# A change to a kernel

A Trainium2 kernel in raw Bass for eight cores. Each change is traced through the code before it is run; then its result is given, and at the end why.

## The inputs

The reference program's inputs, by name, type and shape, before any split over the cores:

~~~text
x: float32 [16, 56, 56, 384]
L0_conv_w_h: float32 [384, 384]
L0_conv_b_h: float32 [384]
L0_conv_w_c: float32 [384, 384]
L0_conv_b_c: float32 [384]
L0_conv_w_r1: float32 [384, 96]
L0_conv_b_r1: float32 [96]
L0_conv_w_r2: float32 [96, 1152]
L0_conv_b_r2: float32 [1152]
L0_conv_w_p: float32 [384, 384]
L0_conv_b_p: float32 [384]
~~~

## The kernel

This version passes the check below. Parts that the changes do not touch are left out, as marked.

~~~python
import numpy as np
import concourse.bass as bass
from concourse import mybir
from contextlib import ExitStack
WINDOW_W, WINDOW_C = 5, 20
LOW, HIGH = WINDOW_C // 2, WINDOW_C - WINDOW_C // 2 - 1
SHIFT_PERIOD = 8
SHIFTS = (-2, -1, 0, 1, 2, 1, 0, -1)
MOVED = tuple(r for r in range(SHIFT_PERIOD) if SHIFTS[r])
STILL = tuple(r for r in range(SHIFT_PERIOD) if not SHIFTS[r])
GROUPS = 32
EPS = 1e-5
TINY = 2.0 ** -63
P = 128
CORES = 8
ERF_TOP = (-2.72614225801306e-10, 2.77068142495902e-08, -2.10102402082508e-06, -5.69250639462346e-05,
           -7.34990630326855e-04, -2.95459980854025e-03, -1.60960333262415e-02)
ERF_LOW = (0.0, 0.0, -1.45660718464996e-05, -2.13374055278905e-04, -1.68282697438203e-03,
           -7.37332916720468e-03, -1.42647390514189e-02)
def geometry(shape):
    B, H, W, C = shape
    g = dict(B=B, H=H, W=W, C=C, KT=C // P, NPX=H * W, ROWS=8)
    g["PITCH"] = W + 2
    g["CHUNKS"] = H // g["ROWS"]
    g["CPX"] = g["ROWS"] * W
    return g
def edge_rows(C):
    KT, rows, at = C // P, [], 0
    for k in range(KT - 1):
        rows.append((k, P - LOW, LOW, at))
        at += LOW
    for k in range(1, KT):
        rows.append((k, 0, HIGH, at))
        at += HIGH
    return rows, at
def channel_slabs(C):
    KT, each = C // P, P // SHIFT_PERIOD
    def block(t, r):
        return [t * P + q * SHIFT_PERIOD + r for q in range(each)]
    last = [block(KT - 1, r) for r in MOVED]
    more = SHIFT_PERIOD - len(MOVED)
    slabs = [sum([block(t, r) for r in MOVED] + last[more * t:more * (t + 1)], []) for t in range(KT - 1)]
    rest = sum(last[more * (KT - 1):], [])
    return slabs, rest, [c for c in range(C) if c % SHIFT_PERIOD in STILL]
def constant_blob(g):
    C, KT, W, H = g["C"], g["KT"], g["W"], g["H"]
    blobs, at = ([], []), {}
    def put(name, a, blob=0):
        full = np.zeros((P, a.shape[1]), np.float32)
        full[:a.shape[0]] = a
        n = sum(b.shape[1] for b in blobs[blob])
        blobs[blob].append(full)
        at[name] = (n, n + a.shape[1])
# ... lines 54 to 61 left out
    slabs, rest, _ = channel_slabs(C)
# ... lines 63 to 70 left out
    rows, _ = edge_rows(C)
# ... lines 72 to 83 left out
    lost = np.stack([s <= -1, s <= -2, s >= 2, s >= 1], 1).astype(np.float64)
# ... lines 85 to 87 left out
    consts, ones = (np.concatenate(b, 1) for b in blobs)
    ones = np.ascontiguousarray(ones).view(np.uint16)[:, 1::2]
    return [np.ascontiguousarray(consts), np.ascontiguousarray(ones).view(np.float32)], at
class Steps:
    def __init__(self, eng, sem, per_image, image):
        self.eng, self.sem, self.per, self.base, self.k = eng, sem, per_image, per_image * image, 0
    def __call__(self, ins):
        self.k += 1
        ins.then_inc(self.sem, 1)
    def settle(self):
        self.eng.wait_ge(self.sem, self.base + self.k)
    def then(self, ins):
        self(ins)
        self.settle()
    def end(self):
        assert self.k == self.per, (self.k, self.per)
def build(nc, g, at, xT, whT, whsT, wcT, w_p, w_r1, w_r2, b_h, b_c, b_p, b_r1, b_r2, blob, ones, outT):
    f32, f16, bf16 = mybir.dt.float32, mybir.dt.float16, mybir.dt.bfloat16
    ALU, ACT, AX = mybir.AluOpType, mybir.ActivationFunctionType, mybir.AxisListType
    B, H, W, C, KT, NPX = (g[k] for k in ("B", "H", "W", "C", "KT", "NPX"))
    ROWS, CHUNKS, CPX, PITCH = (g[k] for k in ("ROWS", "CHUNKS", "CPX", "PITCH"))
    assert B == 2
    CQ = w_r1.shape[1]
    BANK = 512
    HALO = 2 * W
    SLAB = ROWS * PITCH
    LEAD = WINDOW_W
    WS = 64.0
    GM = KT * CHUNKS
    NF = 2 * KT
    SLOT = (0, 1, 2, 0, 1, 2, 1)
    SLOTS = 3
    USES = [SLOT.count(s) for s in range(SLOTS)]
    slabs, rest, still = channel_slabs(C)
    FULL, REST = len(slabs), len(rest)
    REST_K = 3 * REST
    NH = FULL * P + REST_K
    EACH = P // SHIFT_PERIOD
    STILL_AT, STILL_STEP = STILL[0], STILL[1] - STILL[0]
    XG0, XG1, XH, XA = 14, 13, 14, 11
    READS = (6, 5, 4, 0, 1, 2, 3)
    STAGED = (4, 5, 6)
    AHEAD = 2
    EDGES, EDGE_N = edge_rows(C)
    LOWROW = P // 2
    EDGE_K = LOWROW + EDGE_N
# ... lines 134 to 136 left out
    with ctx:
        def sb(name, shape, dt=f32):
            return ctx.enter_context(nc.sbuf_tensor(name, shape, dt))
        def sem(name):
            return ctx.enter_context(nc.semaphore(name))
        cst = sb("cst", [P, blob.shape[1]])
        one16 = sb("one16", [P, 2 * ones.shape[1]], bf16)
# ... lines 144 to 146 left out
        wc = sb("wc", [P, KT, C])
        wcg = sb("wcg", [P, KT, C])
        r_h = sb("r_h", [P, KT, CQ])
        r_c = sb("r_c", [P, KT, CQ])
        cols = sb("cols", [P, 3, KT])
# ... lines 152 to 165 left out
        low = sb("low", [P, 2, 2, KT, SLAB], bf16)
# ... lines 167 to 170 left out
        first_x = [xin[:, c, :, :] for c in range(2)]
# ... lines 172 to 202 left out
        gA = sb("gA", [P, KT])
        gB = sb("gB", [P, KT])
        u = sb("u", [P, KT])
        u16 = sb("u16", [P, KT, 2], f16)
        u2 = sb("u2", [P, KT])
        bsum = sb("bsum", [P, KT])
        yb = sb("yb", [P, KT])
        lost = sb("lost", [P, KT])
        bias2 = sb("bias2", [P, KT])
        tinyc = sb("tinyc", [P, 1])
        ps_m = [ctx.enter_context(nc.psum_tensor(f"ps_m{s}", [P, BANK], f32)) for s in range(2)]
        ps_num = [ctx.enter_context(nc.psum_tensor(f"ps_num{s}", [P, BANK], f32)) for s in range(KT)]
        ps_den = [ctx.enter_context(nc.psum_tensor(f"ps_den{s}", [P, BANK], f32)) for s in range(2)]
        ps_p = ctx.enter_context(nc.psum_tensor("ps_p", [P, BANK], f32))
# ... lines 217 to 219 left out
        S_N, E_N = 2 * KT * SLAB, 2 * SLAB
        XG_N = 2 * KT * (LEAD + SLAB)
        second = [spare[:, 4 * S_N + e * XG_N:4 * S_N + (e + 1) * XG_N].bitcast(f32).rearrange("p (t n) -> p t n", t=KT)
                  for e in range(2)]
        def rows_buffer(done):
            return second if done >= CHUNKS and (done - CHUNKS) % 2 == 0 else (xg, xq)
        def rows_last(done):
            if done == CHUNKS:
                return 0
            return done if done < CHUNKS else done - 1
# ... lines 230 to 235 left out
        def buffer(done):
            return buffers[done % 2 if done < CHUNKS else (2, 3, 1, 0)[(done - CHUNKS) % 4]]
        def last_use(done):
            return max((d for d in range(done) if buffer(d)[0] is buffer(done)[0]), default=None)
        def lent(t, start, n, parts=P):
            return x1T[0:parts, t, start:start + n]
        def by_tile(a):
            return a.rearrange("p (t n) -> p t n", t=KT)
# ... lines 244 to 246 left out
        def k(name, parts=P):
            a, b = at[name]
            return cst[0:parts, a:b]
        def k16(name):
            a, b = at[name]
            return one16[:, a:b]
# ... lines 253 to 259 left out
        def rows_of(a, lead):
            return a[:, lead:lead + SLAB].rearrange("p (r w) -> p r w", w=PITCH)[:, :, 0:W]
        def all_rows(t):
            return t[:, :, LEAD:LEAD + SLAB].rearrange("p t (r w) -> p t r w", w=PITCH)[:, :, :, 0:W]
        def high(a):
            return a.bitcast(bf16).rearrange("p (n h) -> p n h", h=2)[:, :, 1]
        def windows(a):
            return a.rearrange("p (r w) -> p r w", w=PITCH)[:, :, WINDOW_W // 2:WINDOW_W // 2 + W]
        def shifted(eng, slot, times):
            eng.wait_ge(s_sh[slot], 16 * len(MOVES) * times)
            eng.wait_ge(s_shr[slot], 16 * len(REST_MOVES) * times)
        def folded(c):
            return (REST_K if c == FULL else P), (KT + c if c < KT else c - KT)
        def staged(img, d):
            return img > 0 and d in STAGED
        def x_chunk(img, d, part):
            if staged(img, d):
                return stg[:, STAGED.index(d), :, part, :]
            return hl[:, :, part, HALO + d * CPX:HALO + (d + 1) * CPX]
        def x_loaded(img, c):
            return xin[:, c % 2, :, :] if img else first_x[c]
        def x1_all(img, c):
            if img and c < AHEAD:
                return xin[:, c, :, :]
            a = (c - AHEAD if img else c) * CPX
            return x1T[:, :, a:a + CPX]
        def x1_chunk(img, kt, c):
            return x1_all(img, c)[:, kt, :]
        s_const = sem("const_loaded")
        s_w = sem("branch_weights_loaded")
        s_wc = sem("w_c_loaded")
        s_ws = sem("w_h_in_slab_order_loaded")
        s_w2 = sem("w_r2_loaded")
        s_wp = sem("w_p_loaded")
        s_bias = sem("biases_loaded")
        s_one = sem("zeros_and_ones_loaded")
        s_zero = sem("zeros_written")
        s_sR = sem("setup_products")
        s_rw = sem("mean_path_weights_written")
        s_sRc = sem("setup_products_copied")
        s_whi = sem("weights_high_written")
        s_wlo = sem("weights_low_written")
        s_x0 = [sem(f"first_x_loaded{c}") for c in range(CHUNKS)]
        s_x = [sem(f"x_loaded{s}") for s in range(2)]
        s_wsc = sem("weights_scaled")
        s_pl = sem("first_x_low_written")
        s_hi = sem("x_high_written")
        s_pf = sem("x_low_and_stats_written")
        s_sh = [sem(f"shifted_loaded{s}") for s in range(SLOTS)]
        s_shr = [sem(f"shifted_rest_loaded{s}") for s in range(SLOTS)]
        s_pad = sem("pads_written")
        s_c0 = sem("x_stat_steps")
# ... lines 312 to 364 left out
        s_out = sem("out_written")
        s_last = sem("last_out_stored")
        s_st = [sem(f"out_stored{b}") for b in range(2)]
        def wait(eng, s, value):
            if value > 0:
                eng.wait_ge(s, value)
        ROUND_READ = ("read:0 read:1 read:2 read:3 read:4 read:5 read:6 moments0 lost norm0 hidden gate bias",)
        ROUND_FOLD = ("fold:0 fold:1 fold:2 fold:3 fold:4 fold:5",)
        ROUND_FIRST = (
            "project:0.0 keep:0.0 read:0 project:0.1 keep:0.1 project:0.2 keep:0.2 read:1",
            "project:1.0 keep:1.0 read:2 project:1.1 keep:1.1 project:1.2 keep:1.2",
            "project:2.0 keep:2.0 read:3 project:2.1 keep:2.1 project:2.2 keep:2.2",
            "project:3.0 keep:3.0 read:4 project:3.1 keep:3.1 read:5 project:3.2 keep:3.2",
            "project:4.0 keep:4.0 read:6 project:4.1 keep:4.1 moments0 lost project:4.2 keep:4.2",
# ... lines 379 to 381 left out
        ROUND_BOTH = (
# ... lines 383 to 388 left out
        LEFT = CHUNKS - 1
        ROUND_LAST = (
# ... lines 391 to 395 left out
        BY_CHUNK = ("norm", "window", "energy", "edge", "tile")
        def items(words, i):
            for word in " ".join(words).split():
                word, _, img = word.partition("@")
                what, _, at_ = word.partition(":")
                c, _, n = at_.partition(".")
                c, n = int(c or 0), int(n or 0)
                if what not in BY_CHUNK or c < CHUNKS:
                    yield (what, c, n), int(img or i)
        def rounds(do):
            for words, i in ((ROUND_READ, -1), (ROUND_FOLD, 0), (ROUND_FIRST, 0), (ROUND_BOTH, 1), (ROUND_LAST, 2)):
                for it, img in items(words, i):
                    do(it, img)
        PARTED = [(wr2, wr16[:, 0, :], wr16[:, 1, :]), (wp_in, wp16[:, :, 0, :], wp16[:, :, 1, :])]
        EARLY = 2
        BY_ACT = 1
        BY_POOL = (0, 1, 2, 4, 5, 6)
        block = ctx.enter_context(nc.Block())
        def shift(eng, i, c, moves, ready):
            same = [d for d in range(CHUNKS) if SLOT[d] == SLOT[c]]
            prev = [d for d in same if d < c]
            if prev:
                eng.wait_ge(s_mm, GM * i + KT * (prev[-1] + 1))
            elif i:
                eng.wait_ge(s_mm, GM * (i - 1) + KT * (same[-1] + 1))
            for place, row, parts, tiles, src_parts in moves:
                a = HALO + c * CPX - SHIFTS[place] * W
                eng.dma_start(sh[row:row + EACH, SLOT[c], parts, 2:2 + CPX],
                              hl[place:P:SHIFT_PERIOD, tiles, src_parts, a:a + CPX]).then_inc(ready[SLOT[c]], 16)
        MOVES, REST_MOVES = [], []
        for j, place in enumerate(MOVED):
# ... lines 427 to 432 left out
                    REST_MOVES.append((place, copy * REST + more * EACH, 2 * FULL, FULL, part))
        def shifts(eng, what, c, n, i, moves, ready):
            if what == "moments0" and i < 0:
                eng.wait_ge(s_pf, CHUNKS)
                eng.wait_ge(s_pl, len(BY_POOL))
                shift(eng, 0, 1, moves, ready)
            elif what == "hidden":
                eng.wait_ge(s_pad, i + 2)
                shift(eng, i + 1, 0, moves, ready)
                if i < 0:
                    shift(eng, 0, 2, moves, ready)
            elif what == "shift":
                eng.wait_ge(s_pf, CHUNKS * (i + 2))
                shift(eng, i + 1, c, moves, ready)
            elif what == "staged":
                shift(eng, i, 1, moves, ready)
            elif what == "project" and n == KT - 1:
                for d in [d for d in range(c + 1, CHUNKS) if SLOT[d] == SLOT[c]][:1]:
                    if i:
                        eng.wait_ge(s_stc, 16 * len(STAGED))
                    shift(eng, i, d, moves, ready)
        @block.sync
        def _(sp):
            def load_x(c):
                sp.dma_start(first_x[c], x_v[0, READS[c]]).then_inc(s_x0[c], 16)
            def load_w(dst, src, ready):
                sp.dma_start(dst, src.rearrange("(t p) n -> p t n", p=P)).then_inc(ready, 16)
            for c in range(4):
                load_x(c)
            load_w(wh_in, whT, s_w)
            load_w(wr1, w_r1, s_w)
            for c in range(4, CHUNKS):
                load_x(c)
            sp.dma_start(cst[:, :], blob).then_inc(s_const, 16)
            sp.dma_start(one16[:, :].bitcast(f32), ones).then_inc(s_one, 16)
            load_w(wc[:, :, :], wcT, s_wc)
            for n, b in enumerate((b_h, b_c, b_p)):
                sp.dma_start(cols[:, n, :], b.rearrange("(t p) -> p t", p=P),
                             allow_slow_non_contiguous=True).then_inc(s_bias, 16)
            sp.dma_start(br1[:, :], b_r1.rearrange("(p o) -> p o", o=1),
                         allow_slow_non_contiguous=True).then_inc(s_bias, 16)
            sp.dma_start(wr2, w_r2).then_inc(s_w2, 16)
            sp.dma_start(br2[:, :, :], b_r2.rearrange("(t p s) -> p t s", p=P, s=3)).then_inc(s_bias, 16)
            load_w(wp_in, w_p, s_wp)
            load_w(wh[:, :, :], whsT, s_ws)
            def do(it, i):
                what, c, n = it
                if what == "read" and i >= 0 and c + 2 < CHUNKS:
                    img = i + 1
                    sp.wait_ge(s_pf, CHUNKS * img + c + 1)
                    sp.dma_start(xin[:, c % 2, :, :], x_v[img, READS[c + 2]]).then_inc(s_x[c % 2], 16)
                elif what == "fold" and i == 0 and c == NF - 1:
                    sp.wait_ge(s_f, NF)
                    for r in range(2):
                        sp.dma_start(xin[:, r, :, :], x_v[1, READS[r]]).then_inc(s_x[r], 16)
                elif what == "staged":
                    sp.wait_ge(s_mm, GM * i)
                    for m, d in enumerate(STAGED):
                        a = HALO + d * CPX
                        sp.dma_start(hl[:, :, :, a:a + CPX], stg[:, m, :, :, :]).then_inc(s_stc, 16)
                elif what == "energy":
                    done = CHUNKS * (i - 1) + c
                    if i == B:
                        sp.wait_ge(s_zero, 4 + 2 + 2)
                    wait(sp, s_el, done - 1)
                    sp.wait_ge(s_sq, done + 1)
                    sp.wait_ge(s_tap, done + 1)
                    for kt, first, count, row in EDGES:
                        sp.dma_start(buffer(done)[2][row:row + count, :, :],
                                     buffer(done)[0][first:first + count, :, kt, :]).then_inc(s_e[done % 2], 16)
                elif what == "tile" and CHUNKS * (i - 1) + c == CHUNKS * B - 1:
                    sp.wait_ge(s_out, KT * (CHUNKS * B - 1) + n + 1)
                    sp.dma_start(out_v[i - 1, c][:, n, :], x1_chunk(i - 1, n, c)).then_inc(s_last, 16)
                elif what == "tile" and n == KT - 1:
                    done = CHUNKS * (i - 1) + c
                    sp.wait_ge(s_out, KT * (done + 1))
                    sp.dma_start(out_v[i - 1, c], x1_all(i - 1, c)).then_inc(s_st[done % 2], 16)
                shifts(sp, what, c, n, i, MOVES, s_sh)
# ... lines 511 to 514 left out
        def rows_free(eng, done):
            wait(eng, s_q, rows_last(done))
            wait(eng, s_s, KT * rows_last(done))
            if done == CHUNKS:
                eng.wait_ge(s_zero, 4 + 2 + 2)
        def rows_ready(eng, done, kt):
            last = done - CHUNKS
            if done == 0:
                eng.wait_ge(s_xp, kt + 1)
            elif last < 0:
                eng.wait_ge(s_xg, KT * (done - 1) + kt + 1)
            elif kt < BY_ACT:
                eng.wait_ge(s_xg, KT * (CHUNKS - 1) + BY_ACT * last + kt + 1)
            else:
                eng.wait_ge(s_xp, KT + (KT - BY_ACT) * last + kt - BY_ACT + 1)
        def normalise(ops, i, c, tiles, ready):
            done = CHUNKS * (i - 1) + c
            for kt in tiles:
                ops.tensor_scalar(rows_of(rows_buffer(done)[0][:, kt], LEAD),
                                  x1_chunk(i - 1, kt, c).rearrange("p (r w) -> p r w", w=W),
                                  rs1[:, kt:kt + 1], nb1[:, kt:kt + 1], ALU.mult, ALU.add).then_inc(ready, 1)
        @block.gpsimd
        def _(pool):
# ... lines 538 to 541 left out
            def do(it, i):
                what, c, n = it
                if what == "energy" and i < B:
                    done = CHUNKS * (i - 1) + c
                    S = buffer(done)[0]
                    for q, final in ((0, s_sq), (1, s_tap)):
                        pool.wait_ge(final, done + 1)
                        flat = S[:, q, :, :].rearrange("p t n -> p (t n)")
                        nc.gpsimd.tensor_tensor(buffer(done)[1][:, q, :, :].rearrange("p t n -> p (t n)"), flat,
                                                high(flat), ALU.subtract).then_inc(s_lo, 1)
                elif what == "moments1" and i == B:
                    pool.wait_ge(s_mm, GM * B)
                    for free in [*second, *(ed for _, _, ed in buffers[2:])]:
                        nc.gpsimd.memset(free, 0.0).then_inc(s_zero, 1)
                elif what == "norm":
                    pool.wait_ge(s_c1, XG1 * i)
                    rows_free(pool, CHUNKS * (i - 1) + c)
                    normalise(nc.gpsimd, i, c, range(BY_ACT if i == B else 0, KT), s_xp)
                elif what == "tile" and i == B:
                    m = KT * (CHUNKS * (i - 1) + c) + n
                    pool.wait_ge(s_rat, m + 1)
                    pool.wait_ge(s_out, m)
                    x1 = x1_chunk(i - 1, n, c)
                    nc.gpsimd.tensor_tensor(x1, x1, rec[:, m % 2, :], ALU.add).then_inc(s_out, 1)
                elif what == "read" and i < 0:
                    if c in BY_POOL:
                        pool.wait_ge(s_hi, c + 1)
                        nc.gpsimd.tensor_tensor(x_chunk(0, READS[c], 1), first_x[c], x_chunk(0, READS[c], 0),
                                                ALU.subtract).then_inc(s_pl, 1)
                elif what == "norm0" and i < 0:
                    for n, (src, hi, lo) in enumerate(PARTED):
                        pool.wait_ge(s_wsc, n + 1)
                        pool.wait_ge(s_whi, n + 1)
                        nc.gpsimd.tensor_tensor(lo, src, hi, ALU.subtract).then_inc(s_wlo, 1)
                shifts(pool, what, c, n, i, REST_MOVES, s_shr)
            rounds(do)
        def rstd_start(act, s_v, s_l, s_r, var, lnv, rs, i):
            act.wait_ge(s_v, i + 1)
            nc.scalar.activation(lnv[:, :], var[:, :], ACT.Ln).then_inc(s_l, 1)
            act.wait_ge(s_l, i + 1)
            nc.scalar.activation(rs[:, :], lnv[:, :], ACT.Exp, scale=-0.5).then_inc(s_r, 1)
        @block.scalar
        def _(act):
            nc.scalar.preload_act_table_set("natural_log_exp_and_others")
            def part_high(n):
                src, hi, _ = PARTED[n]
                nc.scalar.activation(hi, src, ACT.Copy, scale=WS).then_inc(s_whi, 1)
            def part_scale(n):
                src, _, _ = PARTED[n]
                nc.scalar.activation(src, src, ACT.Copy, scale=WS).then_inc(s_wsc, 1)
            def branch(s, dst, f):
                act.wait_ge(s_sR, s + 1)
                nc.scalar.activation(dst[:, :, :], by_tile(ps_num[s][:, 0:KT * CQ]), ACT.Copy,
                                     scale=f).then_inc(s_rw, 1)
            def do(it, i):
                what, c, n = it
                if what == "norm0":
                    img = i + 1
                    rstd_start(act, s_v0, s_l0, s_r0, var0, lnv0, rs0, img)
                    if img == 0:
                        branch(1, r_c, 1.0)
                    act.wait_ge(s_padv, img + 1)
                    if img:
                        act.wait_ge(s_mm, GM * i + KT)
                        for s in range(SLOTS):
                            shifted(act, s, USES[s] * img)
                    for kt in range(KT):
# ... lines 609 to 611 left out
                    nc.scalar.copy(sh[:, 0, 0:2 * FULL, 1:2],
                                   padv[:, KT:KT + FULL, :].rearrange("p t k -> p (t k)").unsqueeze(2))
                    for a, b, part in ((0, 2 * REST, 0), (2 * REST, REST_K, 1)):
                        ins = nc.scalar.copy(sh[a:b, 0, 2 * FULL, 1:2], padv[a:b, KT + FULL, part:part + 1])
                    ins.then_inc(s_pad, 1)
                    if img == 0:
                        for n, loaded in enumerate((s_w2, s_wp)):
                            act.wait_ge(loaded, 16)
                            part_high(n)
                            part_scale(n)
                elif what == "norm1":
                    rstd_start(act, s_v1, s_l1, s_r1, var1, lnv1, rs1, i - 1)
                elif what == "gate":
                    act.wait_ge(s_am, i + 2)
                    nc.scalar.activation(al[:, :, :], al[:, :, :], ACT.Exp).then_inc(s_ae, 1)
                    act.wait_ge(s_g, i + 2)
                    act.wait_ge(s_pf, CHUNKS * (i + 2))
                    act.wait_ge(s_ws, 16)
                    act.wait_ge(s_wc, 16)
                    for kt in range(KT):
                        nc.scalar.activation(gated_h[:, kt, 0, :], wh[:, kt, 0:NH], ACT.Copy,
                                             scale=gA[:, kt:kt + 1]).then_inc(s_gh, 1)
                    for kt in range(KT):
                        nc.scalar.activation(wcg[:, kt, :], wc[:, kt, :], ACT.Copy,
                                             scale=gB[:, kt:kt + 1]).then_inc(s_gc, 1)
                    for kt in range(KT):
                        act.wait_ge(s_gz, KT * (i + 1) + kt + 1)
                        nc.scalar.copy(gated_c[:, kt, 0, :], wcg[:, kt, :]).then_inc(s_gh, 1)
                elif what == "fold":
# ... lines 641 to 645 left out
                    nc.scalar.activation(w16[0:n, i, c, 0, :], fold_ps[c % len(fold_ps)][0:n, 0:C], ACT.Copy,
                                         scale=rsw[0:n, q:q + 1]).then_inc(s_fh, 1)
                elif what == "read":
                    img, d = i + 1, READS[c]
                    if img:
                        act.wait_ge(s_x[c % 2], 16 * (c // 2 + 1))
                    else:
                        act.wait_ge(s_x0[c], 16)
                    if img and c == 0:
                        act.wait_ge(s_pl, len(BY_POOL))
                        act.wait_ge(s_pf, CHUNKS)
                    if img and not staged(img, d):
                        act.wait_ge(s_mm, GM * i + KT * (d + 1))
                        for e in ((0, 1) if d == 0 else (d + 1,)):
                            nth = sum(1 for f in range(e) if SLOT[f] == SLOT[e])
                            shifted(act, SLOT[e], (USES[SLOT[e]] * i + nth + 1))
                    nc.scalar.copy(x_chunk(img, d, 0), x_loaded(img, c)).then_inc(s_hi, 1)
                    if i < 0 and c == CHUNKS - 1:
                        branch(0, r_h, 2.0)
                elif what == "keep":
                    m = KT * c + n
                    act.wait_ge(s_mm, GM * i + m + 1)
                    if c == 0:
                        act.wait_ge(s_yb, KT * i + n + 1)
                    if n == 0 and i and c >= AHEAD:
                        act.wait_ge(s_st[(c - AHEAD) % 2], 16 * ((c - AHEAD) // 2 + 1))
                    a = 1 if c == 0 else 0
                    nc.scalar.activation(x1_chunk(i, n, c), ps_m[m % 2][:, a:a + CPX], ACT.Identity, bias=yb[:, n:n + 1],
                                         scale=1.0 / WS).then_inc(s_me, 1)
                elif what == "norm" and i == B:
                    act.wait_ge(s_c1, XG1 * B)
                    done = CHUNKS * (i - 1) + c
                    rows_free(act, done)
                    for kt in range(BY_ACT):
                        nc.scalar.activation(rows_of(rows_buffer(done)[0][:, kt], LEAD),
                                             x1_chunk(i - 1, kt, c).rearrange("p (r w) -> p r w", w=W), ACT.Identity,
                                             bias=nb1[:, kt:kt + 1], scale=rs1[:, kt:kt + 1]).then_inc(s_xg, 1)
                elif what == "window":
                    done = CHUNKS * (i - 1) + c
# ... lines 685 to 689 left out
                elif what == "energy":
                    done = CHUNKS * (i - 1) + c
                    act.wait_ge(s_s, KT * (done + 1))
                    S = buffer(done)[0][:, 0, :, :]
# ... lines 694 to 705 left out
        def newton(step, var, rs, tmp):
            step.then(nc.vector.tensor_tensor(tmp[:, :], rs[:, :], rs[:, :], ALU.mult))
            step.then(nc.vector.scalar_tensor_tensor(tmp[:, :], var[:, :], -0.5, tmp[:, :], ALU.mult, ALU.mult))
            step.then(nc.vector.scalar_tensor_tensor(rs[:, :], tmp[:, :], 1.5, rs[:, :], ALU.add, ALU.mult))
        @block.vector
        def _(dve):
            chains = {}
            def bias_sum():
                dve.wait_ge(s_bias, 16 * 5)
                nc.vector.tensor_scalar(bias2[:, :], cols[:, 0, :], 2.0, None, ALU.mult).then_inc(s_sRc, 1)
                dve.wait_ge(s_sRc, 1)
                nc.vector.tensor_tensor(bias2[:, :], bias2[:, :], cols[:, 1, :], ALU.add).then_inc(s_sRc, 1)
            def setup():
                dve.wait_ge(s_sR, 3)
                nc.vector.tensor_tensor(hconst[:, :], hc_ps, br1[:, :], ALU.add).then_inc(s_sRc, 1)
                dve.wait_ge(s_sRc, 3)
            def in_parts(step, mp):
                halves = high(mp[:, :, :, :].rearrange("p t k s -> p (t k s)")).rearrange(
                    "p (t k s) -> p t k s", k=3, s=2)
                step.then(nc.vector.tensor_tensor(mp[:, :, 1, :], mp[:, :, 0, :], halves[:, :, 0, :], ALU.subtract))
                return nc.vector.tensor_tensor(mp[:, :, 2, :], mp[:, :, 1, :], halves[:, :, 1, :], ALU.subtract)
            def joined(step, gs, ps):
                step.then(nc.vector.tensor_reduce(gs[:, :, :], ps.rearrange("p m (k s) -> p m s k", s=2), AX.X,
                                                  ALU.add))
                step.then(nc.vector.tensor_scalar(gs[:, :, :], gs[:, :, :], GROUPS / C, None, ALU.mult))
            def moments(step, st, mp, tmp):
                for kt in range(KT):
                    ins = nc.vector.bn_aggr(mp[:, kt, 0, :], st[:, kt, :, :].rearrange("p c s -> p (c s)"))
                step.then(ins)
                step.then(nc.vector.tensor_tensor(tmp[:, 0:KT], mp[:, :, 0, 0], mp[:, :, 0, 0], ALU.mult))
                step.then(nc.vector.tensor_tensor(mp[:, :, 0, 1], mp[:, :, 0, 1], tmp[:, 0:KT], ALU.add))
            def do(it, i):
                what, c, n = it
                if what == "read":
# ... lines 740 to 742 left out
                    for kt in range(KT):
                        ins = nc.vector.bn_stats(st0[:, kt, d, :], src[:, kt, :])
                    if d in (0, CHUNKS - 1):
                        e, a = (0, 0) if d == 0 else (2, CPX - 2 * W)
                        ins = nc.vector.tensor_reduce(rows[:, :, e:e + 2], src[:, :, a:a + 2 * W].rearrange(
                            "p t (r w) -> p t r w", w=W), AX.X, ALU.add)
                    if img or c not in BY_POOL:
                        dve.wait_ge(s_hi, m + 1)
                        ins = nc.vector.tensor_tensor(x_chunk(img, d, 1), src, x_chunk(img, d, 0), ALU.subtract)
                    ins.then_inc(s_pf, 1)
                elif what == "lost":
                    img = i + 1
                    step = chains["x"]
                    dve.wait_ge(s_const, 16)
                    dve.wait_ge(s_pf, CHUNKS * img + max(READS.index(0), READS.index(CHUNKS - 1)) + 1)
                    step.then(nc.vector.tensor_tensor(
                        rows[:, :, :], rows[:, :, :], k("lost").unsqueeze(1).to_broadcast([P, KT, 4]), ALU.mult))
# ... lines 760 to 797 left out
                elif what == "hidden":
# ... lines 799 to 817 left out
                    step.then(nc.vector.scalar_tensor_tensor(gel[:, :], hp[:, 4:5], 1.0, hp[:, 0:1], ALU.add, ALU.mult))
                    nc.vector.tensor_tensor(gel16[:, 1:2], gel[:, :], gel16[:, 0:1], ALU.subtract).then_inc(s_gel, 1)
                    step.end()
                elif what == "gate":
# ... lines 822 to 827 left out
                    nc.vector.tensor_tensor(al[:, :, :], al[:, :, :], mx[:, :].unsqueeze(2).to_broadcast([P, KT, 3]),
                                            ALU.subtract).then_inc(s_am, 1)
                    dve.wait_ge(s_ae, i + 2)
                    step(nc.vector.tensor_reduce(sm[:, :], al[:, :, :], AX.X, ALU.add))
                    step.then(nc.vector.tensor_tensor(gA[:, :], al[:, :, 0], al[:, :, 1], ALU.add))
                    step.then(nc.vector.reciprocal(sm[:, :], sm[:, :]))
                    nc.vector.scalar_tensor_tensor(gA[:, :], gA[:, :], WS, sm[:, :], ALU.mult, ALU.mult)
                    nc.vector.scalar_tensor_tensor(gB[:, :], al[:, :, 2], WS, sm[:, :], ALU.mult,
                                                   ALU.mult).then_inc(s_g, 1)
                    dve.wait_ge(s_g, i + 2)
                    step(nc.vector.tensor_tensor(u[:, :], gA[:, :], cols[:, 0, :], ALU.mult))
                    step.then(nc.vector.tensor_tensor(u2[:, :], gB[:, :], cols[:, 1, :], ALU.mult))
                    step.then(nc.vector.tensor_tensor(u[:, :], u[:, :], u2[:, :], ALU.add))
                    step.then(nc.vector.tensor_copy(u16[:, :, 0], u[:, :]))
                    step(nc.vector.tensor_tensor(u16[:, :, 1], u[:, :], u16[:, :, 0], ALU.subtract))
                    step.end()
                    for kt in range(KT):
                        dve.wait_ge(s_gh, NF * (i + 1) + kt + 1)
                        nc.vector.scalar_tensor_tensor(gated_h[:, kt, 1, :], wh[:, kt, 0:NH], gA[:, kt:kt + 1],
                                                       gated_h[:, kt, 0, :], ALU.mult, ALU.subtract).then_inc(s_gl, 1)
                    for kt in range(KT):
                        dve.wait_ge(s_gc, KT * (i + 1) + kt + 1)
                        z = wcg[:, kt, STILL_AT:C:STILL_STEP]
                        nc.vector.scalar_tensor_tensor(z, wh[:, kt, NH:NH + len(still)], gA[:, kt:kt + 1], z, ALU.mult,
                                                       ALU.add).then_inc(s_gz, 1)
                    for kt in range(KT):
                        dve.wait_ge(s_gh, NF * (i + 1) + KT + kt + 1)
                        nc.vector.tensor_tensor(gated_c[:, kt, 1, :], wcg[:, kt, :], gated_c[:, kt, 0, :],
                                                ALU.subtract).then_inc(s_gl, 1)
                elif what == "bias":
                    dve.wait_ge(s_b, i + 2)
                    wait(dve, s_yb, KT * (i + 1))
                    nc.vector.tensor_reduce(bsum[:, :], b_ps, AX.X, ALU.add).then_inc(s_bs, 1)
                    dve.wait_ge(s_bs, 2 * (i + 1) + 1)
                    nc.vector.scalar_tensor_tensor(bsum[:, :], bsum[:, :], 1.0 / (WS * WS), cols[:, 2, :], ALU.mult,
                                                   ALU.add).then_inc(s_bs, 1)
                    dve.wait_ge(s_bs, 2 * (i + 1) + 2)
                    nc.vector.tensor_tensor(bsum[:, :], bsum[:, :], gs0[:, 0:KT, 0], ALU.add).then_inc(s_br, 1)
                elif what == "fold":
# ... lines 867 to 876 left out
                    nc.vector.scalar_tensor_tensor(w16[a:b, i, c, part, :], m[a:b, 0:C], rsw[a:b, q:q + 1],
                                                   w16[a:b, i, c, 0, :], ALU.mult, ALU.subtract).then_inc(s_fl, 1)
                elif what == "keep":
                    m = KT * c + n
# ... lines 881 to 956 left out
        def _(pe):
            def group_moments(dst, mp, kinds):
                for q, (kind, m) in enumerate((kind, m) for kind in kinds for m in range(KT)):
                    near = [t for t in range(KT) if f"{kind}{t}{m}" in at]
                    for t in near:
                        last = nc.tensor.matmul(dst[:, q, :], k16(f"{kind}{t}{m}"),
                                                high(mp[:, t, :, :].rearrange("p k s -> p (k s)")),
                                                start=(t == near[0]), stop=(t == near[-1]))
                return last
            def branch(s, src):
                for n in range(KT):
                    for t in range(KT):
                        last = nc.tensor.matmul(ps_num[s][:, n * CQ:(n + 1) * CQ], src[:, t, n * P:(n + 1) * P],
                                                wr1[:, t, :], start=(t == 0), stop=(t == KT - 1))
                last.then_inc(s_sR, 1)
            def bank(done, n, q):
                return (ps_den[(KT * done + n) % 2] if q else ps_num[n])[:, 0:CPX]
            def own_channels(done, n, q):
                m = KT * done + n
                if q:
                    wait(pe, s_ln, m - 1)
                else:
                    wait(pe, s_rat, m - KT + 1)
                S, lo, _ = buffer(done)
                if done < CHUNKS:
                    nc.tensor.matmul(bank(done, n, q), k16("band"), windows(high(S[:, q, n, :])), start=True, stop=False)
                    nc.tensor.matmul(bank(done, n, q), k16("band"), windows(lo[:, q, n, :]), start=False, stop=False)
                else:
                    nc.tensor.matmul(bank(done, n, q), k("band32"), windows(S[:, q, n, :]), start=True, stop=False)
            def near_channels(done, n, q):
                edges = buffer(done)[2]
                nc.tensor.matmul(bank(done, n, q), k16(f"edge{n}")[0:EDGE_K, :], windows(high(edges[0:EDGE_K, q, :])),
                                 start=False, stop=True).then_inc(s_den if q else s_num, 1)
            pe.wait_ge(s_w, 16 * 2)
            branch(0, wh_in)
            def do(it, i):
                what, c, n = it
                if what == "norm0":
                    pe.wait_ge(s_one, 16)
                    pe.wait_ge(s_m0, i + 2)
                    group_moments(stat_ps, mp0, ("group", "slab")).then_inc(s_g0, 1)
                    if i < 0:
                        pe.wait_ge(s_wc, 16)
                        branch(1, wc)
                        pe.wait_ge(s_sRc, 2)
                        for t in range(KT):
                            last = nc.tensor.matmul(hc_ps, wr1[:, t, :], bias2[:, t:t + 1], start=(t == 0),
                                                    stop=(t == KT - 1))
                        last.then_inc(s_sR, 1)
                elif what == "norm1":
                    pe.wait_ge(s_m1, i)
                    group_moments(stat1_ps, mp1, ("group",)).then_inc(s_g1, 1)
                elif what == "hidden":
                    pe.wait_ge(s_hx, i + 2)
                    pe.wait_ge(s_rw, 2)
                    for s, r in enumerate((r_h, r_c)):
                        for t in range(KT):
# ... lines 1014 to 1016 left out
                elif what == "gate":
                    pe.wait_ge(s_gel, i + 2)
                    pe.wait_ge(s_wlo, 1)
                    for m in range(KT):
                        w = wr16[:, :, m * 3 * P:(m + 1) * 3 * P].rearrange("p k (c s) -> p k c s", s=3)
# ... lines 1022 to 1091 left out
def kernel(x, L0_conv_w_h, L0_conv_b_h, L0_conv_w_c, L0_conv_b_c, L0_conv_w_r1, L0_conv_b_r1, L0_conv_w_r2,
# ... lines 1093 to 1096 left out
    B, H, W, C = x.shape
    per = B // CORES
    g = geometry((per, H, W, C))
    (blob, ones), at = constant_blob(g)
    xT = np.ascontiguousarray(x.reshape(B, H * W, C).transpose(0, 2, 1))
    slabs, rest, still = channel_slabs(C)
# ... lines 1103 to 1110 left out
    args = {name: nc.dram_tensor(f"in_{name}", a.shape, mybir.dt.from_np(a.dtype), kind="ExternalInput").ap()
            for name, a in cores[0].items()}
    args["outT"] = nc.dram_tensor("out_xT", (per, C, H * W), mybir.dt.float32, kind="ExternalOutput").ap()
# ... lines 1114 to 1119 left out
~~~

## The check

Each version is built for the chip and then run in the instruction-level simulator with its race detector on. The run must end, and the outputs must be finite and agree with the reference within bounds. A version can fail by a data race, a semaphore race, a deadlock, NaN or inf, wrong values, a read of memory that it has not written, or a refusal by the build. The simulator fills memory that was never written with NaN and refuses most reads of bytes that still belong to an earlier tile.

## Change 1, to the kernel above

~~~diff
--- before.py
+++ after.py
@@ -301,8 +301,8 @@
         s_wlo = sem("weights_low_written")
         s_x0 = [sem(f"first_x_loaded{c}") for c in range(CHUNKS)]
         s_x = [sem(f"x_loaded{s}") for s in range(2)]
-        s_wsc = sem("weights_scaled")
-        s_pl = sem("first_x_low_written")
+        s_pl = sem("first_x_low_written_by_pool")
+        s_dl = sem("last_x_low_written")
         s_hi = sem("x_high_written")
         s_pf = sem("x_low_and_stats_written")
         s_sh = [sem(f"shifted_loaded{s}") for s in range(SLOTS)]
@@ -368,8 +368,8 @@
         def wait(eng, s, value):
             if value > 0:
                 eng.wait_ge(s, value)
-        ROUND_READ = ("read:0 read:1 read:2 read:3 read:4 read:5 read:6 moments0 lost norm0 hidden gate bias",)
-        ROUND_FOLD = ("fold:0 fold:1 fold:2 fold:3 fold:4 fold:5",)
+        ROUND_READ = ("read:0 read:1 read:2 read:3 read:4 read:5 read:6 moments0 lost norm0 part:0 hidden part:1 gate",)
+        ROUND_FOLD = ("fold:0 low bias fold:1 fold:2 fold:3 fold:4 fold:5",)
         ROUND_FIRST = (
             "project:0.0 keep:0.0 read:0 project:0.1 keep:0.1 project:0.2 keep:0.2 read:1",
             "project:1.0 keep:1.0 read:2 project:1.1 keep:1.1 project:1.2 keep:1.2",
@@ -409,7 +409,8 @@
         PARTED = [(wr2, wr16[:, 0, :], wr16[:, 1, :]), (wp_in, wp16[:, :, 0, :], wp16[:, :, 1, :])]
         EARLY = 2
         BY_ACT = 1
-        BY_POOL = (0, 1, 2, 4, 5, 6)
+        BY_POOL = (0, 1, 3, 5)
+        LATER = CHUNKS - 1
         block = ctx.enter_context(nc.Block())
         def shift(eng, i, c, moves, ready):
             same = [d for d in range(CHUNKS) if SLOT[d] == SLOT[c]]
@@ -436,11 +437,12 @@
                 eng.wait_ge(s_pf, CHUNKS)
                 eng.wait_ge(s_pl, len(BY_POOL))
                 shift(eng, 0, 1, moves, ready)
+            elif what == "low":
+                eng.wait_ge(s_dl, 1)
+                shift(eng, 0, 2, moves, ready)
             elif what == "hidden":
                 eng.wait_ge(s_pad, i + 2)
                 shift(eng, i + 1, 0, moves, ready)
-                if i < 0:
-                    shift(eng, 0, 2, moves, ready)
             elif what == "shift":
                 eng.wait_ge(s_pf, CHUNKS * (i + 2))
                 shift(eng, i + 1, c, moves, ready)
@@ -457,15 +459,13 @@
                 sp.dma_start(first_x[c], x_v[0, READS[c]]).then_inc(s_x0[c], 16)
             def load_w(dst, src, ready):
                 sp.dma_start(dst, src.rearrange("(t p) n -> p t n", p=P)).then_inc(ready, 16)
-            for c in range(4):
+            for c in range(CHUNKS):
                 load_x(c)
             load_w(wh_in, whT, s_w)
             load_w(wr1, w_r1, s_w)
-            for c in range(4, CHUNKS):
-                load_x(c)
+            load_w(wc[:, :, :], wcT, s_wc)
+            sp.dma_start(one16[:, :].bitcast(f32), ones).then_inc(s_one, 16)
             sp.dma_start(cst[:, :], blob).then_inc(s_const, 16)
-            sp.dma_start(one16[:, :].bitcast(f32), ones).then_inc(s_one, 16)
-            load_w(wc[:, :, :], wcT, s_wc)
             for n, b in enumerate((b_h, b_c, b_p)):
                 sp.dma_start(cols[:, n, :], b.rearrange("(t p) -> p t", p=P),
                              allow_slow_non_contiguous=True).then_inc(s_bias, 16)
@@ -568,11 +568,6 @@
                         pool.wait_ge(s_hi, c + 1)
                         nc.gpsimd.tensor_tensor(x_chunk(0, READS[c], 1), first_x[c], x_chunk(0, READS[c], 0),
                                                 ALU.subtract).then_inc(s_pl, 1)
-                elif what == "norm0" and i < 0:
-                    for n, (src, hi, lo) in enumerate(PARTED):
-                        pool.wait_ge(s_wsc, n + 1)
-                        pool.wait_ge(s_whi, n + 1)
-                        nc.gpsimd.tensor_tensor(lo, src, hi, ALU.subtract).then_inc(s_wlo, 1)
                 shifts(pool, what, c, n, i, REST_MOVES, s_shr)
             rounds(do)
         def rstd_start(act, s_v, s_l, s_r, var, lnv, rs, i):
@@ -586,9 +581,6 @@
             def part_high(n):
                 src, hi, _ = PARTED[n]
                 nc.scalar.activation(hi, src, ACT.Copy, scale=WS).then_inc(s_whi, 1)
-            def part_scale(n):
-                src, _, _ = PARTED[n]
-                nc.scalar.activation(src, src, ACT.Copy, scale=WS).then_inc(s_wsc, 1)
             def branch(s, dst, f):
                 act.wait_ge(s_sR, s + 1)
                 nc.scalar.activation(dst[:, :, :], by_tile(ps_num[s][:, 0:KT * CQ]), ACT.Copy,
@@ -599,7 +591,8 @@
                     img = i + 1
                     rstd_start(act, s_v0, s_l0, s_r0, var0, lnv0, rs0, img)
                     if img == 0:
-                        branch(1, r_c, 1.0)
+                        act.wait_ge(s_w2, 16)
+                        part_high(0)
                     act.wait_ge(s_padv, img + 1)
                     if img:
                         act.wait_ge(s_mm, GM * i + KT)
@@ -615,10 +608,8 @@
                         ins = nc.scalar.copy(sh[a:b, 0, 2 * FULL, 1:2], padv[a:b, KT + FULL, part:part + 1])
                     ins.then_inc(s_pad, 1)
                     if img == 0:
-                        for n, loaded in enumerate((s_w2, s_wp)):
-                            act.wait_ge(loaded, 16)
-                            part_high(n)
-                            part_scale(n)
+                        act.wait_ge(s_wp, 16)
+                        part_high(1)
                 elif what == "norm1":
                     rstd_start(act, s_v1, s_l1, s_r1, var1, lnv1, rs1, i - 1)
                 elif what == "gate":
@@ -626,6 +617,7 @@
                     nc.scalar.activation(al[:, :, :], al[:, :, :], ACT.Exp).then_inc(s_ae, 1)
                     act.wait_ge(s_g, i + 2)
                     act.wait_ge(s_pf, CHUNKS * (i + 2))
+                    act.wait_ge(s_pl, len(BY_POOL))
                     act.wait_ge(s_ws, 16)
                     act.wait_ge(s_wc, 16)
                     for kt in range(KT):
@@ -653,6 +645,7 @@
                         act.wait_ge(s_x0[c], 16)
                     if img and c == 0:
                         act.wait_ge(s_pl, len(BY_POOL))
+                        act.wait_ge(s_dl, 1)
                         act.wait_ge(s_pf, CHUNKS)
                     if img and not staged(img, d):
                         act.wait_ge(s_mm, GM * i + KT * (d + 1))
@@ -662,6 +655,7 @@
                     nc.scalar.copy(x_chunk(img, d, 0), x_loaded(img, c)).then_inc(s_hi, 1)
                     if i < 0 and c == CHUNKS - 1:
                         branch(0, r_h, 2.0)
+                        branch(1, r_c, 1.0)
                 elif what == "keep":
                     m = KT * c + n
                     act.wait_ge(s_mm, GM * i + m + 1)
@@ -746,10 +740,19 @@
                         e, a = (0, 0) if d == 0 else (2, CPX - 2 * W)
                         ins = nc.vector.tensor_reduce(rows[:, :, e:e + 2], src[:, :, a:a + 2 * W].rearrange(
                             "p t (r w) -> p t r w", w=W), AX.X, ALU.add)
-                    if img or c not in BY_POOL:
+                    if img or c not in (*BY_POOL, LATER):
                         dve.wait_ge(s_hi, m + 1)
                         ins = nc.vector.tensor_tensor(x_chunk(img, d, 1), src, x_chunk(img, d, 0), ALU.subtract)
                     ins.then_inc(s_pf, 1)
+                elif what == "low":
+                    d = READS[LATER]
+                    dve.wait_ge(s_hi, CHUNKS)
+                    nc.vector.tensor_tensor(x_chunk(0, d, 1), first_x[LATER], x_chunk(0, d, 0),
+                                            ALU.subtract).then_inc(s_dl, 1)
+                elif what == "part":
+                    src, hi, lo = PARTED[c]
+                    dve.wait_ge(s_whi, c + 1)
+                    nc.vector.scalar_tensor_tensor(lo, src, WS, hi, ALU.mult, ALU.subtract).then_inc(s_wlo, 1)
                 elif what == "lost":
                     img = i + 1
                     step = chains["x"]
@@ -835,12 +838,6 @@
                     nc.vector.scalar_tensor_tensor(gB[:, :], al[:, :, 2], WS, sm[:, :], ALU.mult,
                                                    ALU.mult).then_inc(s_g, 1)
                     dve.wait_ge(s_g, i + 2)
-                    step(nc.vector.tensor_tensor(u[:, :], gA[:, :], cols[:, 0, :], ALU.mult))
-                    step.then(nc.vector.tensor_tensor(u2[:, :], gB[:, :], cols[:, 1, :], ALU.mult))
-                    step.then(nc.vector.tensor_tensor(u[:, :], u[:, :], u2[:, :], ALU.add))
-                    step.then(nc.vector.tensor_copy(u16[:, :, 0], u[:, :]))
-                    step(nc.vector.tensor_tensor(u16[:, :, 1], u[:, :], u16[:, :, 0], ALU.subtract))
-                    step.end()
                     for kt in range(KT):
                         dve.wait_ge(s_gh, NF * (i + 1) + kt + 1)
                         nc.vector.scalar_tensor_tensor(gated_h[:, kt, 1, :], wh[:, kt, 0:NH], gA[:, kt:kt + 1],
@@ -854,6 +851,12 @@
                         dve.wait_ge(s_gh, NF * (i + 1) + KT + kt + 1)
                         nc.vector.tensor_tensor(gated_c[:, kt, 1, :], wcg[:, kt, :], gated_c[:, kt, 0, :],
                                                 ALU.subtract).then_inc(s_gl, 1)
+                    step(nc.vector.tensor_tensor(u[:, :], gA[:, :], cols[:, 0, :], ALU.mult))
+                    step.then(nc.vector.tensor_tensor(u2[:, :], gB[:, :], cols[:, 1, :], ALU.mult))
+                    step.then(nc.vector.tensor_tensor(u[:, :], u[:, :], u2[:, :], ALU.add))
+                    step.then(nc.vector.tensor_copy(u16[:, :, 0], u[:, :]))
+                    step(nc.vector.tensor_tensor(u16[:, :, 1], u[:, :], u16[:, :, 0], ALU.subtract))
+                    step.end()
                 elif what == "bias":
                     dve.wait_ge(s_b, i + 2)
                     wait(dve, s_yb, KT * (i + 1))
@@ -989,6 +992,8 @@
                                  start=False, stop=True).then_inc(s_den if q else s_num, 1)
             pe.wait_ge(s_w, 16 * 2)
             branch(0, wh_in)
+            pe.wait_ge(s_wc, 16)
+            branch(1, wc)
             def do(it, i):
                 what, c, n = it
                 if what == "norm0":
@@ -996,8 +1001,6 @@
                     pe.wait_ge(s_m0, i + 2)
                     group_moments(stat_ps, mp0, ("group", "slab")).then_inc(s_g0, 1)
                     if i < 0:
-                        pe.wait_ge(s_wc, 16)
-                        branch(1, wc)
                         pe.wait_ge(s_sRc, 2)
                         for t in range(KT):
                             last = nc.tensor.matmul(hc_ps, wr1[:, t, :], bias2[:, t:t + 1], start=(t == 0),
~~~

### Trace

1. The hunks, in order.
 - Semaphores: `s_wsc` goes; `s_pl` is renamed; `s_dl` is new.
 - Rounds: `ROUND_READ` gains `part:0` and `part:1` and loses `bias`; `ROUND_FOLD` gains `low bias` after `fold:0`.
 - `BY_POOL` becomes (0, 1, 3, 5), `LATER` = 6.
 - `shifts`: the copy of chunk 2 moves from `hidden` to `low`, behind `s_dl`.
 - Load order on the sync queue: all x chunks, then `wh_in`, `wr1`, `wc`, `one16`, `cst`.
 - Pool: the two low-part subtractions under `norm0` go.
 - ACT: `part_scale` goes; `part_high(0)` is placed before the `s_padv` wait, `part_high(1)` after `s_pad`; `branch(1, r_c, 1.0)` moves to the last read; `gate` waits on `s_pl`; the second image's first read waits on `s_dl`.
 - DVE: the x-low condition changes; `low` and `part` are new; the `u`/`u16` chain moves to the end of `gate`.
 - PE: `branch(1, wc)` moves ahead of the rounds.

2. Semaphore names. The printed uses of `s_wsc` were the Pool wait and the ACT increment, both removed. `s_dl` is incremented once, by `low`, and every printed wait on it asks for 1. `s_pl` gets four increments, one per member of `BY_POOL`, and its waits use `len(BY_POOL)` = 4. These counts close.

3. Low halves of x. `READS=(6, 5, 4, 0, 1, 2, 3)`. Pool writes reads 0, 1, 3, 5, which are chunks 6, 5, 0, 2. DVE writes reads 2 and 4, chunks 4 and 1, after `dve.wait_ge(s_hi, m + 1)`. Read 6, chunk 3, is left to `low`. For read 6, `s_pf` still gets its increment from the last statistics instruction, so it reaches 7 without the low half of chunk 3. Does a shift read that half early? Shift 1 covers chunk 1 plus or minus two rows of W, so chunks 0 to 2 only; it waits for `s_pf` 7 and `s_pl` 4. Shift 0 covers the halo, chunk 0 and chunk 1. Shift 2 reaches into chunk 3 and now waits `eng.wait_ge(s_dl, 1)`. Both issuing queues carry out the earlier `s_pf` and `s_pl` waits first, which covers chunks 1 and 2. Closed.

4. Slots of those copies. `SLOT=(0, 1, 2, 0, 1, 2, 1)`: shift 2 is the first use of slot 2, so `prev` is empty and image 0 asks for no matmul wait. The move past `hidden` frees no slot and takes none early. For later copies, such as chunk 3 in slot 0, the issuing queue has already passed `s_dl`. Closed.

5. `low` operands. `tensor_tensor` on DVE takes `first_x[6]` and the high half of chunk 3, after `s_hi` 7, that is after ACT has copied all seven chunks. Inputs and output are SBUF over 128 partitions. Where `first_x[6]` lies is in lines left out, so whether `gate` or `fold:0` reuses its bytes cannot be settled. The added ACT wait on `s_pl` covers only the chunks that Pool reads.

6. Weight parts. ACT writes hi = 64·src, and DVE writes lo = src·64 − hi after `dve.wait_ge(s_whi, c + 1)`. The source is now unscaled, so the product by `WS` belongs exactly there. ACT raises `s_whi` to 1 before waiting for `s_padv`, and to 2 after `s_pad`. DVE meets `part:0` after `norm0` and `part:1` after `hidden`. Could `part:0` block the pads that ACT waits for? `part_high(0)` needs only `s_w2`, and earlier steps of `norm0`, so no printed cycle forms. PE `gate` asks for `s_wlo` 1, which `part:0` gives. Closed.

7. Branch products. PE waits `s_wc` 16 and runs `branch(1, wc)` into `ps_num[1]`; branch 0 used `ps_num[0]`. `s_sR` goes 1, 2, and then 3 from the `hc_ps` products, as before. ACT waits 1, then 2. `cst` is waited for by `s_const`, `one16` by `s_one`, so the load order needs no completion order on the queue. Closed.

8. The `u` chain. `step` keeps the same number of calls, and `step.end()` moves with them. It reads `gA`, `gB` and `cols`, after `dve.wait_ge(s_g, i + 2)`. Intermediate instructions do not write those tensors. The PE consumer in `bias` is left out, but it follows `gate`. No order is lost in the printed part.

9. Which image does the moved `bias` serve? The dispatcher is `for words, i in ((ROUND_READ, -1), (ROUND_FOLD, 0), (ROUND_FIRST, 0), ...)`, and items yields `int(img or i)`. Before the change, `bias` sat in `ROUND_READ` and was called with i = −1. Now the word is plain `bias`, with no `@-1`, inside `ROUND_FOLD`, so it is called with i = 0. The neighbouring `fold` indexes image i directly (`w16[0:n, i, c, ...]`), whereas `bias` uses i + 1 for the image.

10. DVE by hand in that call. It begins `dve.wait_ge(s_b, i + 2)`, now 2; the old call asked for 1. Then `wait(dve, s_yb, KT * (i + 1))` asks for 3, where the old call asked for 0 and was skipped. `s_yb` 3 stands for the first image's `yb` being written, which ACT's `keep` waits for at `KT * i + n + 1` with i = 0. The producer of `s_b` and that of `s_yb` are left out, so the decisive test is the one below.

11. Even if both waits were met, the reduction does `.then_inc(s_bs, 1)`, raising `s_bs` from 0 to 1. The next line is `dve.wait_ge(s_bs, 2 * (i + 1) + 1)`, which is 3. The old first call asked for 1, and then 2 after the second increment. The printed increments of `s_bs` are these two, both on DVE, and the second stands behind the wait for 3. No earlier call with i = −1 remains in any round up to this point: `ROUND_READ` no longer holds the word. DVE therefore stays at 1 against 3.

12. Can another engine free it? The one other kind of help would be an increment of `s_bs` elsewhere, but the passing first call's waits 1 and 2 and second call's 3 and 4 match exactly two increments per call. With DVE stopped after `fold:0` and `low`, `fold:1` never gives its `s_fl`, and the first projections lack their weights. The sync queue reaches `fold:5` and waits `sp.wait_ge(s_f, NF)`, or stops later. Nothing finishes the outputs.

13. Weighing. The stop in steps 10 and 11 is met on every schedule, in the first image, before any projection completes. The unseen placement of `first_x[6]` is only a possible race beforehand. The forecast is a hang: DVE waits for a count that only its own later instructions can supply.

Verdict before the run: it deadlocks (chance of passing: 4 in 100).

### Result

The version deadlocked.

~~~text
DeadlockException: Deadlock detected!
simulate(): machine quiescent with 45 timeline(s) still parked — deadlock:
  core 0 I-107: parked on SemWait { wait: SyncWait { sync_type: semaphore, id: 164, ant_name: Some("fold_product"), wait_mode: sem_ge_imm, wait_value: Some(6), wait_reg: None }, receive_overhead_ns: 0 }
  core 0 I-1400: parked on SemWait { wait: SyncWait { sync_type: semaphore, id: 162, ant_name: Some("bias_product"), wait_mode: sem_ge_imm, wait_value: Some(2), wait_reg: None }, receive_overhead_ns: 11 }
  core 0 I-2286: parked on SemWait { wait: SyncWait { sync_type: semaphore, id: 137, ant_name: Some("softmax_steps"), wait_mode: sem_ge_imm, wait_value: Some(22), wait_reg: None }, receive_overhead_ns: 29 }
~~~

## Trying a fix

Steps 9 to 11 found the fault. The message stops earlier, at step 10's `dve.wait_ge(s_b, i + 2)`: `bias_product` asks for 2, since plain `bias` runs with i = 0. `softmax_steps` 22 is likely PE awaiting the second gate; `fold_product` 6 is sync's `NF`.

~~~diff
--- before.py
+++ after.py
@@ -370,5 +370,5 @@
                 eng.wait_ge(s, value)
         ROUND_READ = ("read:0 read:1 read:2 read:3 read:4 read:5 read:6 moments0 lost norm0 part:0 hidden part:1 gate",)
-        ROUND_FOLD = ("fold:0 low bias fold:1 fold:2 fold:3 fold:4 fold:5",)
+        ROUND_FOLD = ("fold:0 low bias@-1 fold:1 fold:2 fold:3 fold:4 fold:5",)
         ROUND_FIRST = (
             "project:0.0 keep:0.0 read:0 project:0.1 keep:0.1 project:0.2 keep:0.2 read:1",
~~~

`items` turns `bias@-1` into i = -1 on every engine, so DVE asks for `s_b` 1, skips `s_yb` and asks for `s_bs` 1 and 2. The word keeps its new place after `fold:0`, and `low` uses no image index. The hidden risks are a PSUM bank shared by `bias` and `fold:0`, and bytes of `first_x[6]` reused before `low`; both rest on left-out lines. A pass is more likely than not. Chance of passing: 82 in 100.

The patched version passed the check.

The run confirms that `bias@-1` cures the fault and leaves `low` and `bias` behind `fold:0`, so no part of the change is given up; it was not run on a chip. It found no second fault behind the first. The declarations behind "bias_product" and "fold_product", and PE's wait for 22, are in left-out lines: the try guessed at the last with "likely" and gave the other two readings without it. No printed line shows another place to mend.

## Why change 1 failed

The dispatcher passes an unmarked word with its round's number, through `int(img or i)`; only `@` overrides it. That rule comes from the code. Before the change, the place of `bias` in `ROUND_READ` supplied i = -1 unmarked.

A chip would stop too, because these are executed semaphore waits whose increments lie behind them, and the Trainium skill's "Debugging Trainium Hangs" lists unsatisfiable waits as a cause of hangs (not run).

The trace in hindsight. Steps 9 and 10 decided it.

Step 11's "DVE therefore stays at 1 against 3" holds only under its own "Even if both waits were met". They were not met: DVE is parked on `s_b`, so the first `s_bs` increment never happens and `s_bs` stays 0. Step 10 is false in "the decisive test is the one below", since its own first wait is the parked one. Step 13 is false where it drops that condition and states the stop of both steps as fact: its "a count that only its own later instructions can supply" describes `s_bs`, not the wait on `s_b` that held DVE.

PE's `bias` lines, the `s_b` producer and the place of `first_x[6]` were left out. The patched version keeps `low` and its read of `first_x[LATER]`, so the simulator found no race there; that settles nothing for a chip.

To carry over. When a word moves between round lists that pass different image numbers, recompute each wait of its branch on every engine with the new number, and name as the stop the first wait that cannot be met.
